# A change to a kernel

A Trainium2 kernel in Tile for eight cores. Each change is traced through the code before it is run; then its result is given, and at the end why.

## The inputs

From the reference program:

~~~python
kernel_name = 'mk_flamingo_gated_d1_seqx_r4_7540d6'
~~~

The reference program's inputs, by name, type and shape, before any split over the cores:

~~~text
x: bfloat16 [64, 128, 512]
ctx_512: bfloat16 [64, 128, 128]
g_xattn: bfloat16 [1]
g_ffn: bfloat16 [1]
L0_ffn_Wr: bfloat16 [512, 32]
L0_ffn_Wg: bfloat16 [32, 512, 352]
L0_ffn_Wu: bfloat16 [32, 512, 352]
L0_ffn_Wd: bfloat16 [32, 352, 512]
L0_ffn_Wsg: bfloat16 [512, 1408]
L0_ffn_Wsu: bfloat16 [512, 1408]
L0_ffn_Wsd: bfloat16 [1408, 512]
L0_ffn_Wse: bfloat16 [512, 1]
~~~

## The kernel

This version passes the check below. Parts that the changes do not touch are left out, as marked.

~~~python
import numpy as np
import concourse.bass as bass
import concourse.tile as tile
from concourse import mybir
BF = mybir.dt.bfloat16
F32 = mybir.dt.float32
ALU = mybir.AluOpType
ACTF = mybir.ActivationFunctionType
AX = mybir.AxisListType
ENG = mybir.EngineType
CORES = ("core_a", "core_b", "hbm")
NT = 8
EPS = 1e-5
BLOCKS = [[1], [2, 3], [4, 5], [0, 6], [7]]
LATE = (5, 6, 7, 0)
SPLIT = (7,)
HOP = 0.2
ATT = [1, 2, 3, 4, 0, 5, 6, 7]
TUNE = {
    "att": [0.0, 10.0, 20.0, 30.0, 40.0, 50.0, 60.0, 70.0], "ffn": [15.0, 35.0, 65.0, 75.0, 85.0],
    "kr": 0.0, "ln1": 0.0, "tr": 0.0, "sc": 0.0, "ex": 0.0, "av": 0.5, "nm": 0.0, "ln2": 0.0, "th": 0.0, "zp": 2.0,
    "fa": -100.0, "dp": 0.2, "moe": -60.0, "op": 0.0,
}
def input_shard_spec():
    return {
        "L0_ffn_Wg": (CORES, None, None),
        "L0_ffn_Wu": (CORES, None, None),
        "L0_ffn_Wd": (CORES, None, None),
    }
def _consts():
    c = np.zeros((128, 452), np.float32)
    c[:, 0:128] = np.eye(128)
    c[:, 128:256] = np.triu(np.ones((128, 128)), 1)
    c[:, 256:384] = 1.0
    c[:, 384:448] = np.arange(64)[None, :] - 2048.0
    even = (np.arange(128) // 16) % 2 == 0
    c[:, 448] = np.where(even, 0.25, 0.0)
    c[:, 449] = np.where(even, 0.0, 0.25)
    c[:, 450] = -0.5
    return c
ORDER = [
    314, 8, 5, 6, 0, 10, 11, 12, 13, 7, 1, 2, 9, 3, 4, 27, 19, 17, 28, 18, 26, 29, 30, 33, 22, 31, 32, 34, 61, 23, 43,
    20, 44, 24, 45, 46, 47, 25, 21, 62, 35, 48, 36, 63, 94, 49, 37, 67, 38, 162, 68, 60, 50, 39, 98, 99, 100, 40, 41,
    64, 65, 66, 42, 77, 51, 52, 78, 128, 79, 53, 80, 81, 54, 55, 69, 56, 82, 70, 132, 83, 340, 71, 134, 133, 315, 84,
    350, 341, 343, 316, 342, 345, 318, 351, 317, 72, 319, 355, 352, 344, 353, 346, 335, 95, 73, 354, 320, 356, 358,
    348, 347, 336, 96, 349, 357, 321, 330, 323, 359, 322, 325, 338, 97, 331, 324, 337, 101, 339, 326, 332, 365, 328,
    333, 327, 102, 74, 334, 366, 129, 103, 368, 57, 360, 104, 367, 130, 369, 105, 75, 106, 131, 76, 361, 329, 107,
    135, 362, 58, 363, 136, 111, 85, 364, 108, 112, 164, 163, 370, 113, 109, 114, 165, 115, 59, 86, 110, 166, 87, 145,
    119, 116, 371, 146, 212, 147, 117, 168, 372, 148, 88, 149, 170, 89, 14, 118, 167, 169, 137, 213, 90, 171, 138, 91,
    172, 139, 214, 92, 140, 120, 150, 141, 216, 373, 93, 151, 121, 217, 173, 218, 152, 142, 122, 174, 215, 123, 143,
    124, 175, 219, 144, 376, 220, 374, 176, 153, 154, 386, 377, 375, 177, 379, 378, 421, 380, 387, 155, 389, 388, 178,
    390, 401, 156, 422, 179, 424, 396, 402, 423, 404, 403, 180, 425, 426, 405, 397, 399, 229, 181, 398, 427, 391, 400,
    429, 428, 230, 430, 280, 231, 406, 232, 392, 381, 394, 393, 407, 409, 395, 408, 233, 182, 410, 382, 384, 221, 383,
    234, 183, 222, 385, 411, 223, 235, 184, 224, 284, 236, 125, 225, 197, 416, 286, 285, 126, 412, 185, 127, 414, 413,
    417, 226, 419, 246, 418, 186, 157, 420, 227, 415, 158, 187, 250, 228, 437, 251, 252, 237, 188, 238, 189, 431, 239,
    438, 190, 240, 439, 191, 192, 440, 241, 432, 242, 193, 159, 473, 160, 433, 161, 443, 474, 476, 441, 475, 434, 448,
    444, 446, 445, 447, 194, 449, 477, 15, 451, 247, 493, 442, 195, 248, 478, 435, 494, 496, 450, 196, 249, 453, 495,
    479, 452, 198, 253, 481, 480, 468, 454, 199, 497, 254, 436, 482, 456, 455, 255, 200, 469, 483, 471, 256, 203, 257,
    201, 470, 204, 258, 457, 488, 472, 205, 202, 484, 486, 206, 485, 458, 489, 209, 207, 259, 490, 491, 263, 210, 487,
    459, 492, 208, 260, 211, 461, 463, 264, 265, 266, 460, 640, 464, 261, 243, 466, 267, 465, 462, 467, 244, 641, 268,
    245, 262, 498, 269, 271, 270, 272, 273, 504, 499, 274, 500, 642, 501, 275, 505, 276, 643, 510, 644, 645, 647, 550,
    502, 511, 513, 648, 560, 512, 551, 503, 514, 553, 552, 554, 520, 646, 561, 563, 562, 655, 564, 521, 651, 523, 522,
    656, 524, 16, 653, 652, 525, 654, 506, 661, 526, 528, 507, 527, 664, 662, 529, 663, 515, 665, 666, 670, 516, 518,
    281, 667, 508, 671, 517, 282, 540, 672, 509, 668, 519, 669, 530, 541, 543, 542, 673, 544, 531, 283, 533, 532, 657,
    674, 555, 658, 534, 649, 556, 659, 558, 650, 557, 287, 660, 535, 559, 288, 675, 536, 538, 537, 277, 545, 676, 278,
    539, 279, 677, 546, 548, 297, 547, 678, 683, 549, 298, 681, 684, 682, 685, 299, 689, 686, 690, 691, 300, 687, 692,
    301, 679, 688, 289, 680, 302, 290, 567, 693, 303, 291, 292, 304, 694, 293, 294, 568, 295, 565, 569, 296, 570, 305,
    306, 695, 566, 307, 308, 571, 309, 696, 310, 572, 697, 613, 573, 614, 616, 583, 615, 574, 576, 623, 575, 584, 577,
    617, 608, 586, 585, 624, 626, 587, 618, 698, 625, 609, 627, 611, 598, 610, 619, 621, 612, 588, 620, 599, 622, 601,
    593, 600, 589, 602, 591, 311, 590, 578, 594, 312, 592, 596, 595, 603, 313, 579, 597, 581, 580, 699, 604, 606, 582,
    605, 607, 628, 700, 634, 629, 630, 635, 631, 636, 637, 632, 633, 638, 639,
]
class Op:
    def __init__(self, n, eng, dur, fn, deps, prio, acq, rel, lat):
        self.n, self.eng, self.dur, self.fn, self.deps, self.prio = n, eng, dur, fn, deps, prio
        self.acq, self.rel, self.lat, self.end = acq, rel, lat, None
class Sched:
    def __init__(self, pools):
        self.pools = {k: [0.0] * n for k, n in pools.items()}
        self.ops, self.slot = [], {}
    def add(self, eng, dur, fn, deps=(), prio=0.0, acq=(), rel=(), lat=0.0):
        op = Op(len(self.ops), eng, dur, fn, [d for d in deps if d is not None], prio, list(acq), list(rel), lat)
        self.ops.append(op)
        return op
    def run(self, fixed=None):
        holds, ends = {}, {}
        for op in self.ops:
            for k in op.rel:
                holds[k] = holds.get(k, 0) + 1
        free, todo, order = {}, list(self.ops), []
        given = [self.ops[i] for i in fixed] if fixed else None
        def start(op):
            if any(d.end is None for d in op.deps):
                return None
            t = free.get(op.eng, 0.0)
            for d in op.deps:
                t = max(t, d.end + d.lat + (HOP if d.eng != op.eng else 0.03))
            need = {}
            for key, names in op.acq:
                c = [(self.pools[p][i], p, i) for p in names for i in range(len(self.pools[p]))
                     if self.pools[p][i] is not None and (p, i) not in need.values()]
                if not c:
                    return None
                a, p, i = min(c, key=lambda x: x[0])
                need[key] = (p, i)
                t = max(t, a + HOP)
            return t, op, need
        while todo:
            if given:
                t, op, need = start(given[len(order)])
            else:
                per = {}
                for op in todo:
                    s = start(op)
                    if s:
                        per.setdefault(op.eng, []).append(s)
                best = []
                for c in per.values():
                    t0 = min(x[0] for x in c)
                    best.append(min((x for x in c if x[0] <= t0 + 0.05), key=lambda x: (x[1].prio, x[1].n)))
                t, op, need = min(best, key=lambda x: x[0])
            for key, (p, i) in need.items():
                self.pools[p][i] = None
                self.slot[key] = (p, i)
            warm = op.eng != "PE" or t >= 3.2
            op.start, op.end = t, t + op.dur * (1.0 if warm else 1.65)
            free[op.eng] = op.end
            for k in op.rel:
                holds[k] -= 1
                ends[k] = max(ends.get(k, 0.0), op.end)
                if holds[k] == 0 and k in self.slot:
                    p, i = self.slot[k]
                    self.pools[p][i] = ends[k]
            todo.remove(op)
            order.append(op)
        return order
def kernel(tc: tile.TileContext, ins: dict, outs: list) -> None:
    nc = tc.nc
    x, ctx = ins["x"], ins["ctx_512"]
    out = outs[0]
    table = nc.inline_tensor(_consts(), name="ctab")
    GROUP = [list(range(8))]
    from contextlib import ExitStack
    with ExitStack() as es:
        P1 = es.enter_context(tc.tile_pool(name="p1", bufs=1))
        PS = es.enter_context(tc.tile_pool(name="ps", bufs=1, space=bass.MemoryType.PSUM))
        pid_s = nc.sync.partition_id()
        pid_v = nc.vector.partition_id()
        xs = P1.tile([128, NT, 512], BF, name="xs")
        cx = P1.tile([128, NT, 128], BF, name="cx")
# ... lines 151 to 159 left out
        cf = P1.tile([128, 452], F32, name="cf")
        nc.scalar.dma_start(cf[:], table[:, :])
        gx = P1.tile([128, 2], BF, name="gx")
        nc.scalar.dma_start(gx[:, 0:1], ins["g_xattn"][:].partition_broadcast(128))
        nc.scalar.dma_start(gx[:, 1:2], ins["g_ffn"][:].partition_broadcast(128))
        wr = P1.tile([128, 4, 33], BF, name="wr")
        nc.scalar.dma_start(wr[:, :, 0:32], ins["L0_ffn_Wr"][:, :].rearrange("(c p) e -> p c e", p=128))
        nc.scalar.dma_start(wr[:, :, 32:33], ins["L0_ffn_Wse"][:, :].rearrange("(c p) e -> p c e", p=128))
        wsg = P1.tile([128, 4, 1408], BF, name="wsg")
        wsu = P1.tile([128, 4, 1408], BF, name="wsu")
        wsd = P1.tile([128, 11, 512], BF, name="wsd")
# ... lines 171 to 177 left out
        weg = P1.tile([128, 4, 4, 352], BF, name="weg")
        weu = P1.tile([128, 4, 4, 352], BF, name="weu")
        wed = P1.tile([128, 4, 3, 512], BF, name="wed")
# ... lines 181 to 190 left out
        ident = P1.tile([128, 128], BF, name="ident")
        nc.vector.tensor_copy(ident[:], cf[:, 0:128])
        tri = P1.tile([128, 128], BF, name="tri")
        nc.gpsimd.tensor_copy(tri[:], cf[:, 128:256])
        ones = P1.tile([128, 128], BF, name="ones")
        nc.gpsimd.tensor_copy(ones[:], cf[:, 256:384])
        nhalf = cf[:, 450:451]
        tg = P1.tile([128, 2], F32, name="tg")
        nc.scalar.activation(tg[:], gx[:], ACTF.Tanh)
        tgq = P1.tile([128, 2], F32, name="tgq")
        nc.vector.tensor_scalar(tgq[:, 0:1], tg[:, 1:2], 0.25, None, op0=ALU.mult)
        nc.vector.tensor_scalar(tgq[:, 1:2], tg[:, 1:2], 0.5, None, op0=ALU.mult)
        va = P1.tile([128, NT, 8, 17], BF, name="va")
        rtg = P1.tile([128, 1], F32, name="rtg")
# ... lines 205 to 207 left out
        okk = P1.tile([128, NT, 8, 1], F32, name="okk")
        okm = P1.tile([128, 1], F32, name="okm")
        xz = P1.tile([128, 512], F32, name="xz")
        h0 = P1.tile([128, 578], BF, name="h0")
        hT = [P1.tile([128, 4, 128 * len(js)], BF, name=f"hT{b}") for b, js in enumerate(BLOCKS)]
        sgg = P1.tile([128, NT], F32, name="sgg")
        g0 = P1.tile([128, 8, 578], BF, name="g0")
        rt = P1.tile([128, 8, 512], BF, name="rt")
        cnt = P1.tile([128, 33], F32, name="cnt")
        every = [P1.tile([128, 8, 512], BF, name=f"every{i}") for i in range(4)]
        thp = P1.tile([128, NT], F32, name="thp")
# ... lines 219 to 221 left out
        BANK = {"s": 0, "g": 4, "m": 6}
        def builder(sd, arrive, hold):
            st, early = {}, hold["early"]
            def ps(key, shape, dt=F32):
                p, i = sd.slot[key]
                t = PS.tile(shape, dt, name="bank", tag=f"b{BANK[p] + i}")
                st[key] = t
                return t
            def sb(key, shape, dt=BF):
                p, i = sd.slot[key]
                t = P1.tile(shape, dt, name=p, tag=f"{p}_{i}")
                st[key] = t
                return t
            def keys(lo, hi, pool, tag, prio):
# ... lines 236 to 238 left out
                def f1():
                    st["sq", lo] = P1.tile([128, n, 8, 16], F32, name="sq", tag=tag)
                    eng.tensor_tensor(st["sq", lo][:], c4, c4, op=ALU.mult)
                def f2():
                    n2 = P1.tile([128, n, 8], F32, name=f"n2{lo}")
                    nc.vector.tensor_reduce(n2[:], st["sq", lo][:], axis=AX.X, op=ALU.add)
                    nc.vector.tensor_scalar(okk[:, js].rearrange("t j k o -> t j (k o)"), n2[:], 200.0, None, op0=ALU.is_le)
# ... lines 246 to 249 left out
            def layernorm(tag, src, dsts, deps, prio, acq=(), dur=0.33, pool=False, halves=None):
                def f0():
                    b8 = st["b8", tag] = P1.tile([128, 14], F32, name=f"b8{tag}")
                    nc.vector.bn_stats(b8[:, 0:6], src[:, 0:256])
                def f1():
                    if halves is None:
                        b8 = P1.tile([128, 14], F32, name=f"b8{tag}")
# ... lines 257 to 267 left out
                def f2():
                    mv, rs = st["ln", tag]
                    nc.gpsimd.tensor_tensor(rs, rs, nhalf, op=ALU.pow)
                def f3():
                    mv, rs = st["ln", tag]
                    for dst in dsts():
                        (nc.gpsimd if pool else nc.vector).tensor_scalar(dst, src, mv[:, 0:1], rs, op0=ALU.subtract, op1=ALU.mult)
# ... lines 275 to 281 left out
            def attn(j, prio, kdep, z=False, slow=False, after=None):
                z = z or slow
                lead = j == 1 and not slow
                nq = 2 if z else 1
                okd, vad = kdep
                K = lambda *a: a + (j,)
                ov = {}
                def zt():
                    ov["elo"] = P1.tile([128, 2, 4, 4, 128], BF, name="elo_all", tag="ov0")
                    ov["nf"] = P1.tile([128, 512], F32, name="nf", tag="ov1")
                    ov["ef"] = P1.tile([128, 2, 512], F32, name="ef", tag="ov2")
                    o3 = P1.tile([128, 4, 512], BF, name="o3", tag="ov3")
                    ov["lo"], ov["hl"] = o3[:, 0], o3[:, 1].rearrange("p (c t) -> p c t", c=4)
                    ov["qt"] = o3[:, 2:4].rearrange("p n (c t) -> p n c t", c=4)
                def fkr():
                    kr = sb(K("kr"), [128, 8, 4, 16])
                    src = cx[:, j].rearrange("t (k d) -> t k d", d=16).unsqueeze(2).broadcast_to([128, 8, 4, 16])
                    if slow:
                        nc.gpsimd.tensor_copy(kr[:], src)
                    else:
                        (nc.vector if lead else nc.gpsimd).tensor_tensor(
                            kr[:], src, okk[:, j].unsqueeze(2).broadcast_to([128, 8, 4, 16]), op=ALU.mult)
                okr = sd.add("DVE" if lead else "POOL", 0.57 if lead else 1.0, fkr, [okd, arrive.get("cx"), after], prio + (0.5 if lead else TUNE["kr"]), acq=[(K("kr"), ["kr"])])
                def dst1():
                    xn = sb(K("xn"), [128, 512])
                    if z:
                        zt()
                        return [xn[:], ov["nf"][:]]
                    return [xn[:]]
# ... lines 311 to 314 left out
                def ftk():
                    sb(K("kt"), [128, 2, 4, 128])
                    kp = ps(K("ktp"), [128, 4, 128], BF)
                    krv = st[K("kr")][:].rearrange("t k g d -> t (k g d)")
                    for c in range(4):
                        nc.tensor.transpose(kp[:, c], krv[:, 128 * c:128 * c + 128], ident[:])
# ... lines 321 to 323 left out
                def ftq():
                    if not z:
                        ov["qt"] = sb(K("qt"), [128, 1, 4, 128])[:]
                    qp = ps(K("qtp"), [128, nq, 4, 128], BF)
                    for n, src in enumerate((st[K("xn")][:], ov["lo"]) if z else (st[K("xn")][:],)):
                        for c in range(4):
                            nc.tensor.transpose(qp[:, n, c], src[:, 128 * c:128 * c + 128], ident[:])
# ... lines 331 to 333 left out
                for g in range(2):
                    def fsc(g=g):
                        sp = [ps(K("s", g, i), [128, 4, 128]) for i in range(4)]
                        for cc_ in range(2):
                            for par in range(2):
                                for n in range(nq):
                                    for i in range(4):
                                        r = slice(32 * i, 32 * i + 32)
                                        k_, q_ = st[K("kt")][r, par, 2 * g + cc_], ov["qt"][r, n, 2 * g + cc_]
                                        if slow:
                                            k_, q_ = q_, k_
                                        nc.tensor.matmul(sp[i][:, 2 * cc_ + par], k_, q_, start=n == 0, stop=n == nq - 1,
                                                         tile_position=(32 * i, 0))
                    osc = sd.add("PE", 0.37 * nq, fsc, [oe0, oe1, oqe], prio + TUNE["sc"], acq=[(K("s", g, i), ["s", "g", "m"] if lead and g else ["s"]) for i in range(4)],
                                 rel=[K("kt"), K("qt")])
                    exs = []
                    for i in range(4):
                        acq = [(K("e", g), ["e"])] if i == 0 else []
                        def first(g=g, i=i):
                            if i == 0:
                                sb(K("e", g), [128, 4, 4, 128])
                        eb = lambda i=i: ov["ef"][:, i % 2].rearrange("p (h t) -> p h t", h=4)
                        if slow:
                            def fex(g=g, i=i, first=first, eb=eb):
                                first()
                                sp = st[K("s", g, i)]
                                mx = P1.tile([128, 4, 1], F32, name="mx")
# ... lines 361 to 363 left out
                                eh = P1.tile([128, 2, 4, 128], BF, name="eh", tag="a_0")
                                nc.vector.tensor_copy(eh[:, 0], eb())
                                nc.vector.tensor_tensor(eh[:, 1], eb(), eh[:, 0], op=ALU.subtract)
                                etp = PS.tile([128, 2, 4, 128], BF, name="etp", tag="b4")
# ... lines 368 to 373 left out
                        else:
                            def fex(g=g, i=i, first=first, eb=eb):
                                first()
                                nc.scalar.activation(st[K("e", g)][:, i], st[K("s", g, i)][:], ACTF.Exp)
                                if z:
                                    nc.scalar.activation(eb(), st[K("s", g, i)][:], ACTF.Exp)
                            prev = [exs[-1]] if exs else []
                            if z and len(prevz) >= 2:
                                prev.append(prevz[-2])
                            o = sd.add("ACT", 0.48 * nq, fex, [osc] + prev, prio + TUNE["ex"], acq=acq, rel=[K("s", g, i)])
# ... lines 384 to 390 left out
                    def fav(g=g):
                        av = ps(K("av", g), [128, 16, 17])
                        for i in range(4):
                            for cc_ in range(2):
                                for par in range(2):
                                    hd = 8 * cc_ + 2 * i + par
                                    for n in range(nq):
                                        ex = (ov["elo"][:, g] if n else st[K("e", g)])[:, i, 2 * cc_ + par]
                                        nc.tensor.matmul(av[:, hd], ex, va[:, j, 4 * g + hd // 4], start=n == 0, stop=n == nq - 1)
                    oav = sd.add("PE", 0.38 * nq, fav, exs + [vad], prio + (TUNE["av"] if g == 0 else 0), acq=[(K("av", g), ["m"])], rel=[K("e", g)])
                    def fnm(g=g):
                        av = st[K("av", g)]
                        rc = P1.tile([128, 16, 1], F32, name="rc")
                        nc.vector.reciprocal(rc[:], av[:, :, 16:17])
                        rc2 = rc
                        if z:
                            rc2 = P1.tile([128, 16, 1], F32, name="rc2")
                            nc.vector.tensor_scalar(rc2[:], rc[:], tg[:, 0:1], None, op0=ALU.mult)
                        tm = sb(K("tm", g), [128, 16, 16], F32)
                        nc.vector.tensor_tensor(tm[:], av[:, :, 0:16], rc2[:].broadcast_to([128, 16, 16]), op=ALU.mult)
                    onm = sd.add("DVE", 0.75 if z else 0.6, fnm, [oav], prio + TUNE["nm"], acq=[(K("tm", g), ["tm"])], rel=[K("av", g)])
                    def fad(g=g):
                        xo = xz[:] if z else xs[:, j]
                        gs = slice(256 * g, 256 * g + 256)
                        (nc.vector if lead else nc.gpsimd).tensor_tensor(
                            xo[:, gs], st[K("tm", g)][:].rearrange("s h d -> s (h d)"), xs[:, j, gs], op=ALU.add)
                    adds.append(sd.add("DVE" if lead else "POOL", 0.35 if lead else 0.63, fad, [onm], prio + TUNE["nm"], rel=[K("tm", g)]))
                def dst2():
                    if z:
                        return [h0[:, 0:512], ov["nf"][:]]
                    return [sb(K("h"), [128, 512])[:]]
                oh = layernorm(f"2_{j}", xz[:] if z else xs[:, j], dst2, adds, prio + TUNE["ln2"], halves=adds, acq=[(K("h"), ["h"])], dur=0.8 if z else 0.33)
                hv = lambda: h0[:, 0:512] if z else st[K("h")][:]
                blk, pos = next((b, js.index(j)) for b, js in enumerate(BLOCKS) if j in js)
                if slow:
                    blk, pos = 0, 0
                hs = hT[blk][:, :, 128 * pos:128 * pos + 128]
                def fth():
                    hp = ps(K("htp"), [128, 4, 128], BF)
                    for c in range(4):
                        nc.tensor.transpose(hp[:, c], hv()[:, 128 * c:128 * c + 128], ident[:])
# ... lines 432 to 436 left out
                    def ftl():
                        hp = ps(K("hlp"), [128, 4, 128], BF)
                        for c in range(4):
                            nc.tensor.transpose(hp[:, c], ov["lo"][:, 128 * c:128 * c + 128], ident[:])
                    otl = sd.add("PE", 0.3, ftl, [ol2], prio, acq=[(K("hlp"), ["m"])])
                    ohl = sd.add("DVE", 0.33, lambda: nc.vector.tensor_copy(ov["hl"], st[K("hlp")][:]), [otl], prio, rel=[K("hlp")])
                def fzp():
                    zp = ps(K("zp"), [128, 33])
                    if z:
                        for n, hh in enumerate((hs, ov["hl"])):
                            for c in range(4):
                                nc.tensor.matmul(zp[:], hh[:, c], wr[:, c], start=n + c == 0, stop=n + c == 4)
                    else:
                        for c in range(4):
                            nc.tensor.matmul(zp[:, 32:33], hs[:, c], wr[:, c, 32:33], start=c == 0, stop=c == 3)
                ozp = sd.add("PE", 0.09 * nq, fzp, [ohs, ohl, arrive["wr"]], prio + TUNE["zp"], acq=[(K("zp"), ["m"])])
                def fth2():
                    nc.scalar.activation(thp[:, j:j + 1], st[K("zp")][:, 32:33], ACTF.Tanh, scale=0.5)
# ... lines 455 to 457 left out
                if z:
                    def fr1():
                        lg = P1.tile([128, 32], F32, name="lg")
                        nc.vector.tensor_copy(lg[:], st[K("zp")][:, 0:32])
                        t8 = P1.tile([128, 8], F32, name="t8")
                        nc.vector.max(t8[:], lg[:])
                        nm = P1.tile([128, 1], F32, name="nm")
                        nc.vector.tensor_scalar(nm[:], t8[:, 0:1], -1.0, None, op0=ALU.mult)
                        st["rt"] = (lg, t8, nm)
                    def fr2():
                        lg, t8, nm = st["rt"]
                        pe = P1.tile([128, 32], F32, name="pe")
                        nc.scalar.activation(pe[:], lg[:], ACTF.Exp, bias=nm[:])
                        st["pe"] = pe
                    def fr3():
                        lg, t8, nm = st["rt"]
                        nc.vector.tensor_scalar(h0[:, 544:576], lg[:], t8[:, 3:4], None, op0=ALU.is_ge)
                        pm_ = P1.tile([128, 32], F32, name="pm_")
                        nc.vector.tensor_tensor(pm_[:], st["pe"][:], h0[:, 544:576], op=ALU.mult)
                        sm = P1.tile([128, 1], F32, name="sm")
                        nc.vector.reduce_sum(sm[:], pm_[:], axis=AX.X)
                        rv = P1.tile([128, 1], F32, name="rv")
                        nc.vector.reciprocal(rv[:], sm[:])
                        nc.vector.tensor_scalar(h0[:, 512:544], pm_[:], rv[:], None, op0=ALU.mult)
                        if not slow:
                            nc.vector.tensor_reduce(okm[:], okk[:].rearrange("t j k o -> t (j k o)"), axis=AX.X, op=ALU.min)
                            nc.vector.tensor_scalar(h0[:, 576:577], okm[:], -1.0, 1.0, op0=ALU.mult, op1=ALU.add)
# ... lines 485 to 489 left out
            def emit(j, yk, cs, dep, prio):
                ev = every[(j - 1) % 4]
                def fbc():
                    c = hold["cc"]
                    sem = c.sems[hold["n"]]
                    hold["n"] += 1
                    c.remote_dma_broadcast_einops(ev[:, :, cs], st[yk][:, cs], remote_sem=sem, repeat="R p f -> S p R f")
                    c.wait_inc(sem, 16, acquire=[ev[:, :, cs]])
                def fst():
                    nc.sync.dma_start(out[8 * j:8 * j + 8, :, cs].rearrange("r t c -> t r c"), ev[:, :, cs])
# ... lines 500 to 503 left out
                o = sd.add("DMA", 3.18 * part, nop, [o], prio, lat=1.0)
                if j not in LATE:
                    early.append(o)
            def ffn(b, js, deps, gates, prio, held_js=(0,), gpool=("g",)):
                n = 128 * len(js)
                B = lambda *a: a + (b, js[0])
                outs_a = []
                for f in range(11):
                    def fgu(f=f):
                        gu = ps(B("gu", f), [128, 2, 256])
                        for k, w in enumerate((wsg, wsu)):
                            for c in range(4):
                                nc.tensor.matmul(gu[:, k, 0:n], w[:, c, 128 * f:128 * f + 128], hT[b][:, c, 0:n], start=c == 0, stop=c == 3)
                    o = sd.add("PE", 8 * n / 1950, fgu, deps + [arrive["w1" if f < 3 else "w2"]], prio + f * 0.01,
                               acq=[(B("gu", f), gpool)])
                    def fta(f=f):
                        t = sb(B("t", f), [128, 256])
                        nc.scalar.activation(t[:, 0:n], st[B("gu", f)][:, 0, 0:n], ACTF.Tanh, scale=0.5)
                    ot = sd.add("ACT", 0.05 + n * 0.00084, fta, [o], TUNE["fa"] + prio * 0.01, acq=[(B("t", f), ["t"])])
                    def fp(f=f):
                        p = sb(B("p", f), [128, 256])
                        nc.vector.scalar_tensor_tensor(p[:, 0:n], st[B("t", f)][:, 0:n], 1.0, st[B("gu", f)][:, 0, 0:n], op0=ALU.add, op1=ALU.mult)
                    op = sd.add("DVE", 0.07 + n * 0.00105, fp, [ot], TUNE["fa"] + prio * 0.01, acq=[(B("p", f), ["p"])], rel=[B("gu", f), B("t", f)])
                    copy = True
                    ou = None
                    if copy:
                        def fu(f=f):
                            u = sb(B("u", f), [128, 256])
                            nc.scalar.copy(u[:, 0:n], st[B("gu", f)][:, 1, 0:n])
                        ou = sd.add("ACT", 0.05 + n * 0.00084, fu, [o, ot], TUNE["fa"] + prio * 0.01, acq=[(B("u", f), ["u"])], rel=[B("gu", f)])
                    def fa(f=f, copy=copy):
                        if f == 0:
                            sb(B("a"), [128, 11, 256])
                        src = st[B("u", f)][:, 0:n] if copy else st[B("gu", f)][:, 1, 0:n]
                        (nc.gpsimd if f % 2 else nc.vector).tensor_tensor(st[B("a")][:, f, 0:n], st[B("p", f)][:, 0:n], src, op=ALU.mult)
                    oa = sd.add("POOL" if f % 2 else "DVE", 0.1 + n * 0.00195 if f % 2 else 0.07 + n * 0.00052, fa, [op, ou] + outs_a[:1], TUNE["fa"] + prio * 0.01,
                                acq=[(B("a"), ["a"])] if f == 0 else [], rel=[B("p", f), B("u", f) if copy else B("gu", f)])
                    outs_a.append(oa)
                last = None
                held = {}
                for q, j in enumerate(js):
                    cuts = (0, 256, 512) if j in SPLIT and j not in held_js else (0, 512)
                    yk = ("y", j)
                    for k in range(len(cuts) - 1):
                        cs = slice(cuts[k], cuts[k + 1])
                        def fdp(q=q, cs=cs, k=k):
                            dp = ps(B("dp", q, k), [128, cs.stop - cs.start])
                            for f in range(11):
                                nc.tensor.matmul(dp[:], st[B("a")][:, f, 128 * q:128 * q + 128], wsd[:, f, cs], start=f == 0, stop=f == 10)
# ... lines 553 to 558 left out
                            def fy(q=q, cs=cs, k=k, j=j, yk=yk):
                                if k == 0:
                                    sb(yk, [128, 512])
                                nc.vector.scalar_tensor_tensor(st[yk][:, cs], st[B("dp", q, k)][:], sgg[:, j:j + 1], xs[:, j, cs], op0=ALU.mult, op1=ALU.add)
# ... lines 563 to 567 left out
            def moe(dep, held, prio, prev=None, j=0):
                def fg():
                    c = hold["cc"]
                    sem = c.sems[hold["n"]]
                    hold["n"] += 1
                    c.remote_dma_broadcast_einops(g0[:], h0[:], remote_sem=sem, repeat="R p f -> S p R f")
                    c.wait_inc(sem, 16, acquire=[g0[:]])
                og = sd.add("POOL", 0.95, fg, [dep], prio, lat=0.15)
                og = sd.add("DMA", 3.3, nop, [og], prio, lat=0.8)
                T = {}
                def tile_(name, shape, dt=BF, tag=None):
                    T[name] = P1.tile(shape, dt, name=name, tag=tag or name)
                    return T[name]
                def f1():
                    mo, wo, cu = tile_("mo", [128, 8, 4]), tile_("wo", [128, 8, 4]), tile_("cu", [128, 8, 4])
                    nc.vector.tensor_copy(mo[:], g0[:, :, bass.ds(544 + pid_v * 4, 4)])
                    nc.vector.tensor_copy(wo[:], g0[:, :, bass.ds(512 + pid_v * 4, 4)])
                    nc.vector.memset(cu[:, 0], 0.0)
                    for i in range(1, 8):
                        nc.vector.tensor_tensor(cu[:, i], cu[:, i - 1], mo[:, i - 1], op=ALU.add)
                o1 = sd.add("DVE", 1.6, f1, [og], prio)
                def f2():
                    pp = ps(("pp",), [128, 8, 4])
                    nc.tensor.matmul(pp[:].rearrange("p i e -> p (i e)"), tri[:], T["mo"][:].rearrange("p i e -> p (i e)"), start=True, stop=False)
                    nc.tensor.matmul(pp[:].rearrange("p i e -> p (i e)"), ones[:], T["cu"][:].rearrange("p i e -> p (i e)"), start=False, stop=True)
                o2 = sd.add("PE", 0.45, f2, [o1], prio, acq=[(("pp",), ["m"])])
                def f3():
                    qs = tile_("qs", [128, 32, 1], F32)
                    qs3 = qs[:].rearrange("p (i e) o -> p i (e o)", e=4)
                    nc.vector.scalar_tensor_tensor(qs3, T["mo"][:], -2048.0, st[("pp",)][:], op0=ALU.mult, op1=ALU.add)
                    if prev is not None:
                        po = tile_("po", [128, 1, 4], F32)
                        nc.vector.tensor_copy(po[:, 0], prev[:, bass.ds(pid_v * 4, 4)])
                        nc.vector.tensor_tensor(qs3, qs3, po[:].broadcast_to([128, 8, 4]), op=ALU.add)
                    tile_("dm", [128, 32, 64], BF, "ov2")
# ... lines 603 to 605 left out
                    def f4(k=k):
                        nc.vector.tensor_tensor(T["dm"][:, 8 * k:8 * k + 8], T["qs"][:, 8 * k:8 * k + 8].broadcast_to([128, 8, 64]),
                                                cf[:, 384:448].unsqueeze(1).broadcast_to([128, 8, 64]), op=ALU.is_equal)
                    dms.append(sd.add("DVE", 0.6, f4, [o3], prio))
                dmv = lambda: T["dm"][:].rearrange("t (i e) p -> t i (e p)", e=4)
                def fcp():
                    cp = ps(("cp",), [128, 33])
                    for i in range(8):
                        nc.tensor.matmul(cp[:], ones[:], g0[:, i, 544:577], start=i == 0, stop=i == 7)
                def fce():
                    if prev is None:
                        nc.vector.tensor_copy(cnt[:], st[("cp",)][:])
                    else:
                        nc.vector.tensor_tensor(cnt[:, 0:32], cnt[:, 0:32], st[("cp",)][:, 0:32], op=ALU.add)
# ... lines 620 to 623 left out
                    def fxe(k=k):
                        if k == 0:
                            tile_("xy", [128, 2048], BF, "ov3")
                        xp = ps(("xp", k), [128, 2, 256])
                        for c2 in range(2):
                            c = 2 * k + c2
                            for i in range(8):
                                nc.tensor.matmul(xp[:, c2], g0[:, i, 128 * c:128 * c + 128], dmv()[:, i], start=i == 0, stop=i == 7)
# ... lines 632 to 634 left out
                def fwp():
                    wp = ps(("wp",), [128, 2, 4])
                    for hf in range(2):
                        for i in range(8):
                            nc.tensor.matmul(wp[:, hf], dmv()[:, i, 128 * hf:128 * hf + 128], T["wo"][:, i], start=i == 0, stop=i == 7)
                def fws():
                    ws = tile_("ws", [128, 2], F32)
                    for hf in range(2):
                        for q in range(2):
                            r = slice(64 * q, 64 * q + 64)
                            nc.vector.tensor_scalar(ws[r, hf:hf + 1], st[("wp",)][r, hf, 2 * hf + q:2 * hf + q + 1], tgq[r, 1:2], None, op0=ALU.mult)
# ... lines 646 to 649 left out
                    def fdt(hf=hf):
                        if hf == 0:
                            tile_("dt", [128, 2, 8, 128], BF, "ov1")
                        tp = ps(("tp", hf), [128, 8, 128], BF)
                        for i in range(8):
                            nc.tensor.transpose(tp[:, i], dmv()[:, i, 128 * hf:128 * hf + 128], ident[:])
# ... lines 656 to 658 left out
                for e in range(4):
                    def feg(e=e):
                        xe = T["xy"][:, 0:1024].rearrange("p (c s) -> p c s", c=4)
                        if e == 0:
                            tile_("ea", [128, 4, 3, 64], BF, "ov4")
                        gp = ps(("gp", e), [128, 2, 3, 64])
                        for k, w in enumerate((weg, weu)):
                            for f in range(3):
                                m = 128 if f < 2 else 96
                                for c in range(4):
                                    nc.tensor.matmul(gp[0:m, k, f], w[:, e, c, 128 * f:128 * f + m], xe[:, c, 64 * e:64 * e + 64], start=c == 0, stop=c == 3)
                    PARTS = ((128, slice(0, 2)), (96, slice(2, 3)))
                    def fet(e=e):
                        et = tile_(f"et{e % 2}", [128, 3, 64])
                        for m, fs in PARTS:
                            nc.scalar.activation(et[0:m, fs], st[("gp", e)][0:m, 0, fs], ACTF.Tanh, scale=0.5)
                    def fep(e=e):
                        ep, et, gp = tile_(f"ep{e % 2}", [128, 3, 64]), T[f"et{e % 2}"], st[("gp", e)]
                        for m, fs in PARTS:
                            nc.vector.scalar_tensor_tensor(ep[0:m, fs], et[0:m, fs], 1.0, gp[0:m, 0, fs], op0=ALU.add, op1=ALU.mult)
                            nc.vector.tensor_tensor(T["ea"][0:m, e, fs], ep[0:m, fs], gp[0:m, 1, fs], op=ALU.mult)
                    o = sd.add("PE", 0.92, feg, xes + [arrive["we"], fe], prio + 0.1 * e, acq=[(("gp", e), ["m"])])
                    fe = fe or o
                    o = sd.add("ACT", 0.27, fet, [o] + eas[-2:-1], prio + 0.1 * e)
                    eas.append(sd.add("DVE", 0.93, fep, [o], prio + 0.1 * e, rel=[("gp", e)]))
                yes = []
                for hf in range(2):
                    def fye(hf=hf):
                        yp = ps(("yp", hf), [128, 512])
                        for q in range(2):
                            for f in range(3):
                                m = 128 if f < 2 else 96
                                nc.tensor.matmul(yp[64 * q:64 * q + 64], T["ea"][0:m, 2 * hf + q, f], wed[0:m, 2 * hf + q, f], start=f == 0, stop=f == 2)
# ... lines 692 to 696 left out
                    def fop(i=i):
                        if i == 0:
                            tile_("pt", [128, 8, 512], BF, "ov0")
                        op_ = ps(("op", i), [128, 512])
                        for hf in range(2):
                            nc.tensor.matmul(op_[:], T["dt"][:, hf, i], T["xy"][:, 1024 + 512 * hf:1536 + 512 * hf], start=hf == 0, stop=hf == 1)
# ... lines 703 to 708 left out
                def fa2a():
                    c = hold["cc"]
                    sem = c.sems[hold["n"]]
                    hold["n"] += 1
                    c.remote_dma_broadcast_einops(rt[:], T["pt"][:], remote_sem=sem, rearrange="R p S f -> S p R f")
                    c.wait_inc(sem, 16, acquire=[rt[:]])
                oa = sd.add("POOL", 0.95, fa2a, pts, prio, lat=0.15)
                oa = sd.add("DMA", 2.9, nop, [oa], prio, lat=0.8)
                def fsm():
                    sp_ = ps(("sum",), [128, 512])
                    for i in range(8):
                        nc.tensor.matmul(sp_[:], ident[:], rt[:, i], start=i == 0, stop=i == 7)
                osm = sd.add("PE", 2.1, fsm, [oa], prio, acq=[(("sum",), ["m"])])
                yk = ("y", j)
                def ffin():
                    y = sb(yk, [128, 512])
                    nc.vector.tensor_tensor(y[:], st[("sum",)][:], xz[:], op=ALU.add)
                o = sd.add("DVE", 0.62, ffin, [osm, held], prio, acq=[(yk, ["y"])], rel=[("sum",)])
                emit(j, yk, slice(0, 512), o, prio)
            prevz = []
            return keys, attn, ffn, moe
        def at(sd, t):
            o = sd.add("X%g" % t, t, lambda: None)
            return o
        def unfilled(dst):
            mn = P1.tile([128, 1], F32, name="mn")
            nc.vector.tensor_reduce(mn[:], cnt[:, 0:32], axis=AX.X, op=ALU.min)
            fl = P1.tile([128, 1], F32, name="fl")
            nc.vector.tensor_scalar(fl[:], mn[:], 64.0, None, op0=ALU.is_lt)
            nc.vector.tensor_tensor(dst, fl[:], cnt[:, 32:33], op=ALU.add)
        shared = [g0[:], rt[:]]
        evs = [e[:] for e in every]
        hold = {"n": 0, "early": [], "sw": None}
        with ExitStack() as cs_:
            def enter(outs_, n):
                cm = tc.collective(replica_groups=GROUP, shared_outs=outs_, sems=n)
                hold["cm"], hold["cc"], hold["n"] = cm, cm.__enter__(), 0
            def switch():
                hold["cm"].__exit__(None, None, None)
                enter([*shared, *evs], 6)
            enter([*shared, *evs], 6)
            sd = Sched(pools)
            arrive = {("cx", 1): at(sd, 2.3), ("cx", 2): at(sd, 4.6), ("cx", 0): at(sd, 4.9), "wr": at(sd, 5.6), "w1": at(sd, 9.0), "w2": at(sd, 15.0), "wsd": at(sd, 19.5), "we": at(sd, 36.0)}
            for j, t in ((1, 1.9), (2, 5.3), (3, 20.0), (4, 23.5), (0, 24.0), (5, 33.0), (6, 33.0), (7, 33.0)):
                arrive["x", j] = at(sd, t)
            hold["sw"] = sd.add("POOL", 2.5, switch, [], -70)
            zz = P1.tile([128, 128], BF, name="zz", tag="t_0")
            nc.gpsimd.memset(zz[:], 0.0)
            spun = PS.tile([128, 128], F32, name="bank", tag="b5")
            keys, attn, ffn, moe = builder(sd, arrive, hold)
            k1 = keys(1, 2, False, "ov1", 0)
            k2 = keys(2, 8, True, "ov2", 3)
            k0 = keys(0, 1, True, "ov1", 5)
            for o in k0:
                o.deps.append(k1[0])
            res = {}
            for n, j in enumerate(ATT):
                kd = k1 if j == 1 else k0 if j == 0 else k2
                if j == 0:
                    kd = (sd.add("DVE", 0.0, lambda: None, [k0[0], k2[0]]), k0[1])
                res[j] = attn(j, TUNE["att"][n], kd, z=j == 0, after=res[ATT[n - 2]][3] if n > 1 else None)
            dma0 = sd.add("DMA", 36.0, nop, [], -1000)
            held = None
            for b, js in enumerate(BLOCKS):
                hd = ffn(b, js, [res[j][0] for j in js], [res[j][1] for j in js], TUNE["ffn"][b],
                         gpool=("g", "m", "s") if b >= 3 else ("g", "m"))
                held = hd.get(0, held)
            moe(res[0][2], held, TUNE["moe"])
            hold["sw"].deps.extend(hold["early"])
            with tc.manual_schedule(engines={ENG.PE, ENG.Activation, ENG.DVE, ENG.Pool, ENG.SP}):
                pe, spin = -1.2, True
                for op in sd.run(ORDER):
                    if op.eng == "PE":
                        spin = spin and op.start < 20.0 and not any(q[0] == "gu" for q, _ in op.acq)
                        for _ in range(int((op.start - pe - 0.3) / (0.107 if op.start < 3.4 else 0.066)) if spin else 0):
                            nc.tensor.matmul(spun[:], zz[:], zz[:], start=True, stop=True)
                        pe = op.end
                    op.fn()
                gi = P1.tile([128, 2], mybir.dt.int32, name="gi")
                unfilled(gi[:, 0:1])
                flag = nc.values_load(gi[0:1, 0:1], min_val=0, max_val=2048)
            hold["cm"].__exit__(None, None, None)
        print("estimate", max(o.end for o in sd.ops))
        with tc.If(flag > 0):
            for j in range(NT):
                if j == 0:
                    nc.vector.tensor_copy(gi[:, 1:2], cnt[:, 32:33])
                else:
                    unfilled(gi[:, 1:2])
                go = nc.values_load(gi[0:1, 1:2], min_val=0, max_val=2048)
                with tc.If(go > 0):
                    if j == 0:
                        nc.vector.memset(cnt[:, 0:32], 0.0)
                    nc.gpsimd.memset(va[:, j, :, 16:17], 1.0)
                    nc.sync.dma_start(xs[:, j], xr[:, j])
                    with tc.collective(replica_groups=GROUP, shared_outs=[*shared, *evs], sems=3) as c2:
                        sd = Sched(pools)
                        zero = at(sd, 0.0)
                        arrive = dict.fromkeys(["cx", "wr", "w1", "w2", "wsd", "we", ("x", j)], zero)
                        keys, attn, ffn, moe = builder(sd, arrive, {"cc": c2, "n": 0, "early": [], "sw": None})
                        r = attn(j, 0.0, (None, None), slow=True)
                        hd = ffn(0, [j], [r[0]], [r[1]], 10.0, held_js=(j,))
                        moe(r[2], hd[j], 5.0, prev=cnt, j=j)
                        for op in sd.run():
                            op.fn()
~~~

## The check

Each version is built for the chip and then run in the instruction-level simulator with its race detector on. The run must end, and the outputs must be finite and agree with the reference within bounds. A version can fail by a data race, a semaphore race, a deadlock, NaN or inf, wrong values, a read of memory that it has not written, or a refusal by the build. The simulator fills memory that was never written with NaN and refuses most reads of bytes that still belong to an earlier tile. Tile gives a tile its slot at its first write; tiles of one tag take their slots in the order in which the code first writes them, while other ready work may be reordered; a deadlock over slots is found when the kernel is built.

## Change 1, to the kernel above

~~~diff
--- before.py
+++ after.py
@@ -11,13 +11,13 @@
 CORES = ("core_a", "core_b", "hbm")
 NT = 8
 EPS = 1e-5
-BLOCKS = [[1], [2, 3], [4, 5], [0, 6], [7]]
+BLOCKS = [[1], [2, 3], [0, 4], [5, 6], [7]]
 LATE = (5, 6, 7, 0)
 SPLIT = (7,)
 HOP = 0.2
-ATT = [1, 2, 3, 4, 0, 5, 6, 7]
+ATT = [1, 2, 3, 0, 4, 5, 6, 7]
 TUNE = {
-    "att": [0.0, 10.0, 20.0, 30.0, 40.0, 50.0, 60.0, 70.0], "ffn": [15.0, 35.0, 65.0, 75.0, 85.0],
+    "att": [0.0, 10.0, 20.0, 30.0, 40.0, 50.0, 60.0, 70.0], "ffn": [15.0, 35.0, 55.0, 75.0, 85.0],
     "kr": 0.0, "ln1": 0.0, "tr": 0.0, "sc": 0.0, "ex": 0.0, "av": 0.5, "nm": 0.0, "ln2": 0.0, "th": 0.0, "zp": 2.0,
     "fa": -100.0, "dp": 0.2, "moe": -60.0, "op": 0.0,
 }
@@ -39,36 +39,36 @@
     c[:, 450] = -0.5
     return c
 ORDER = [
-    314, 8, 5, 6, 0, 10, 11, 12, 13, 7, 1, 2, 9, 3, 4, 27, 19, 17, 28, 18, 26, 29, 30, 33, 22, 31, 32, 34, 61, 23, 43,
-    20, 44, 24, 45, 46, 47, 25, 21, 62, 35, 48, 36, 63, 94, 49, 37, 67, 38, 162, 68, 60, 50, 39, 98, 99, 100, 40, 41,
-    64, 65, 66, 42, 77, 51, 52, 78, 128, 79, 53, 80, 81, 54, 55, 69, 56, 82, 70, 132, 83, 340, 71, 134, 133, 315, 84,
-    350, 341, 343, 316, 342, 345, 318, 351, 317, 72, 319, 355, 352, 344, 353, 346, 335, 95, 73, 354, 320, 356, 358,
-    348, 347, 336, 96, 349, 357, 321, 330, 323, 359, 322, 325, 338, 97, 331, 324, 337, 101, 339, 326, 332, 365, 328,
-    333, 327, 102, 74, 334, 366, 129, 103, 368, 57, 360, 104, 367, 130, 369, 105, 75, 106, 131, 76, 361, 329, 107,
-    135, 362, 58, 363, 136, 111, 85, 364, 108, 112, 164, 163, 370, 113, 109, 114, 165, 115, 59, 86, 110, 166, 87, 145,
-    119, 116, 371, 146, 212, 147, 117, 168, 372, 148, 88, 149, 170, 89, 14, 118, 167, 169, 137, 213, 90, 171, 138, 91,
-    172, 139, 214, 92, 140, 120, 150, 141, 216, 373, 93, 151, 121, 217, 173, 218, 152, 142, 122, 174, 215, 123, 143,
-    124, 175, 219, 144, 376, 220, 374, 176, 153, 154, 386, 377, 375, 177, 379, 378, 421, 380, 387, 155, 389, 388, 178,
-    390, 401, 156, 422, 179, 424, 396, 402, 423, 404, 403, 180, 425, 426, 405, 397, 399, 229, 181, 398, 427, 391, 400,
-    429, 428, 230, 430, 280, 231, 406, 232, 392, 381, 394, 393, 407, 409, 395, 408, 233, 182, 410, 382, 384, 221, 383,
-    234, 183, 222, 385, 411, 223, 235, 184, 224, 284, 236, 125, 225, 197, 416, 286, 285, 126, 412, 185, 127, 414, 413,
-    417, 226, 419, 246, 418, 186, 157, 420, 227, 415, 158, 187, 250, 228, 437, 251, 252, 237, 188, 238, 189, 431, 239,
-    438, 190, 240, 439, 191, 192, 440, 241, 432, 242, 193, 159, 473, 160, 433, 161, 443, 474, 476, 441, 475, 434, 448,
-    444, 446, 445, 447, 194, 449, 477, 15, 451, 247, 493, 442, 195, 248, 478, 435, 494, 496, 450, 196, 249, 453, 495,
-    479, 452, 198, 253, 481, 480, 468, 454, 199, 497, 254, 436, 482, 456, 455, 255, 200, 469, 483, 471, 256, 203, 257,
-    201, 470, 204, 258, 457, 488, 472, 205, 202, 484, 486, 206, 485, 458, 489, 209, 207, 259, 490, 491, 263, 210, 487,
-    459, 492, 208, 260, 211, 461, 463, 264, 265, 266, 460, 640, 464, 261, 243, 466, 267, 465, 462, 467, 244, 641, 268,
-    245, 262, 498, 269, 271, 270, 272, 273, 504, 499, 274, 500, 642, 501, 275, 505, 276, 643, 510, 644, 645, 647, 550,
-    502, 511, 513, 648, 560, 512, 551, 503, 514, 553, 552, 554, 520, 646, 561, 563, 562, 655, 564, 521, 651, 523, 522,
-    656, 524, 16, 653, 652, 525, 654, 506, 661, 526, 528, 507, 527, 664, 662, 529, 663, 515, 665, 666, 670, 516, 518,
-    281, 667, 508, 671, 517, 282, 540, 672, 509, 668, 519, 669, 530, 541, 543, 542, 673, 544, 531, 283, 533, 532, 657,
-    674, 555, 658, 534, 649, 556, 659, 558, 650, 557, 287, 660, 535, 559, 288, 675, 536, 538, 537, 277, 545, 676, 278,
-    539, 279, 677, 546, 548, 297, 547, 678, 683, 549, 298, 681, 684, 682, 685, 299, 689, 686, 690, 691, 300, 687, 692,
-    301, 679, 688, 289, 680, 302, 290, 567, 693, 303, 291, 292, 304, 694, 293, 294, 568, 295, 565, 569, 296, 570, 305,
-    306, 695, 566, 307, 308, 571, 309, 696, 310, 572, 697, 613, 573, 614, 616, 583, 615, 574, 576, 623, 575, 584, 577,
-    617, 608, 586, 585, 624, 626, 587, 618, 698, 625, 609, 627, 611, 598, 610, 619, 621, 612, 588, 620, 599, 622, 601,
-    593, 600, 589, 602, 591, 311, 590, 578, 594, 312, 592, 596, 595, 603, 313, 579, 597, 581, 580, 699, 604, 606, 582,
-    605, 607, 628, 700, 634, 629, 630, 635, 631, 636, 637, 632, 633, 638, 639,
+    314, 8, 5, 6, 0, 10, 11, 12, 13, 7, 1, 2, 9, 3, 4, 27, 19, 17, 28, 18, 26, 29, 30, 33, 20, 31, 32, 34, 61, 35, 43,
+    36, 25, 44, 21, 62, 45, 23, 22, 46, 63, 47, 24, 67, 94, 128, 37, 48, 68, 38, 49, 60, 98, 39, 50, 99, 40, 100, 41,
+    64, 65, 42, 66, 51, 69, 52, 70, 71, 53, 72, 54, 73, 55, 74, 56, 77, 75, 335, 78, 129, 315, 336, 338, 350, 79, 337,
+    76, 316, 340, 318, 351, 317, 80, 330, 85, 319, 81, 339, 365, 352, 353, 331, 333, 345, 354, 366, 332, 341, 95, 368,
+    360, 334, 346, 348, 367, 96, 347, 361, 320, 349, 369, 363, 362, 57, 343, 97, 321, 325, 364, 58, 342, 59, 101, 344,
+    323, 322, 326, 134, 324, 102, 328, 355, 135, 136, 111, 327, 356, 130, 82, 358, 178, 112, 113, 179, 131, 114, 115,
+    132, 180, 116, 357, 103, 133, 104, 117, 105, 83, 137, 118, 106, 359, 181, 107, 182, 84, 138, 183, 86, 139, 329,
+    184, 108, 87, 140, 370, 109, 88, 110, 141, 14, 119, 142, 120, 89, 143, 371, 90, 185, 121, 144, 91, 186, 372, 122,
+    92, 123, 145, 124, 373, 93, 146, 376, 147, 151, 377, 379, 378, 381, 152, 212, 380, 213, 374, 125, 396, 382, 153,
+    126, 384, 214, 375, 127, 416, 383, 154, 215, 385, 406, 397, 155, 399, 398, 417, 400, 419, 148, 418, 407, 420, 409,
+    408, 421, 156, 149, 410, 411, 150, 157, 422, 424, 423, 158, 426, 163, 425, 412, 195, 159, 414, 413, 427, 219, 391,
+    429, 428, 196, 415, 220, 197, 430, 246, 160, 392, 198, 393, 401, 394, 161, 199, 395, 250, 402, 162, 200, 251, 252,
+    187, 403, 386, 404, 164, 188, 405, 189, 201, 216, 165, 190, 218, 202, 217, 166, 387, 191, 169, 167, 389, 221, 388,
+    168, 192, 390, 222, 437, 193, 223, 224, 194, 225, 203, 204, 229, 205, 438, 170, 230, 280, 206, 226, 231, 171, 232,
+    227, 439, 172, 233, 175, 207, 173, 228, 174, 208, 440, 284, 176, 286, 285, 443, 237, 177, 209, 483, 444, 446, 210,
+    445, 478, 640, 484, 447, 15, 441, 211, 486, 247, 458, 479, 641, 481, 485, 248, 487, 453, 480, 459, 249, 461, 482,
+    460, 253, 454, 234, 462, 254, 456, 488, 455, 457, 235, 442, 255, 489, 431, 236, 491, 490, 256, 642, 492, 257, 258,
+    259, 238, 643, 432, 239, 263, 448, 644, 240, 264, 433, 646, 265, 241, 647, 449, 260, 242, 434, 463, 450, 451, 261,
+    266, 452, 648, 243, 267, 468, 262, 645, 464, 466, 244, 465, 268, 469, 467, 651, 471, 271, 269, 435, 470, 270, 245,
+    436, 472, 655, 272, 652, 473, 656, 273, 653, 274, 474, 476, 475, 477, 275, 654, 493, 276, 661, 494, 496, 495, 670,
+    497, 662, 663, 516, 277, 506, 517, 278, 519, 518, 279, 667, 507, 509, 508, 541, 510, 668, 520, 669, 551, 542, 544,
+    543, 664, 545, 552, 554, 553, 526, 665, 555, 666, 521, 527, 529, 528, 671, 530, 500, 672, 522, 524, 523, 525, 673,
+    501, 536, 281, 502, 674, 657, 282, 537, 503, 539, 511, 538, 658, 283, 540, 287, 512, 659, 288, 514, 513, 546, 660,
+    515, 675, 504, 547, 549, 548, 649, 676, 531, 505, 550, 650, 677, 532, 534, 685, 533, 678, 556, 535, 686, 681, 557,
+    559, 683, 558, 682, 560, 297, 16, 684, 689, 298, 567, 690, 299, 300, 301, 691, 568, 289, 692, 302, 569, 290, 687,
+    303, 291, 688, 570, 679, 304, 292, 561, 680, 293, 693, 694, 571, 294, 562, 295, 498, 563, 296, 572, 305, 306, 695,
+    499, 307, 308, 564, 309, 696, 310, 697, 623, 311, 573, 624, 312, 626, 625, 608, 698, 313, 574, 576, 565, 583, 575,
+    609, 577, 627, 618, 611, 610, 584, 586, 612, 598, 585, 619, 587, 621, 578, 620, 599, 601, 622, 588, 600, 579, 566,
+    602, 581, 613, 580, 699, 589, 582, 591, 593, 590, 614, 592, 616, 603, 615, 594, 617, 596, 595, 604, 597, 606, 605,
+    607, 628, 700, 634, 629, 630, 635, 631, 636, 637, 632, 633, 638, 639,
 ]
 class Op:
     def __init__(self, n, eng, dur, fn, deps, prio, acq, rel, lat):
~~~

### Trace

1. The diff, in order.
 - `BLOCKS` goes from `[4, 5], [0, 6]` to `[0, 4], [5, 6]`. It touches the `hT` columns, the `ffn` groups and the `held` op.
 - `ATT` places sequence 0 before 4. This renumbers the ops of j=0 and j=4 and moves the `after` links.
 - `TUNE["ffn"][2]` goes from 65 to 55, a priority only.
 - `ORDER` is replaced. It fixes the order in which instructions are written, and through `sd.run(ORDER)` also the choice of slots: `b0` to `b7` in PSUM and the `p_i` tags in SBUF.

2. Op numbers are needed to read `ORDER`.
 - The eight first `at` ops are 0-7, the `x` arrivals 8-15, and `hold["sw"]` is 16. Three `keys` calls at three ops each give 17-25.
 - A plain attention has 34 ops: kr, three for the first layernorm, `ftk` with two evacuations, `ftq` with one, twice eight for the heads, four for the second layernorm, and five at the end.
 - That puts j=1 at 26-59, j=2 at 60-93 and j=3 at 94-127. In the new version j=0 takes 128-177 (128 is the joining DVE op) and j=4 takes 178-211. j=5, 6, 7 fill 212-313, and 314 is `dma0`, which agrees with the head of `ORDER`.
 - The blocks start at 315, 376, 443, 506 and 573, and `moe` starts at 640.

3. Does `BLOCKS` break the columns of `hT`? `blk, pos = next((b, js.index(j)) ...)` gives j=0 block 2 position 0, and j=4 block 2 position 1. `hT[2]` has 256 columns, and `fdp` uses the same q. In `ffn`, j=0 is still in `held_js`, and `held = hd.get(0, held)` takes it from block 2. This closes.

4. Do the collective's semaphores run out?
 - Before op 16 the calls are `fg` (640) and the emits of j=1 to 4, the last being 502. That is 5 of 6.
 - After op 16 come j=5 (563), j=6 (569), two halves of j=7 (630, 636), the exchange (693) and j=0 (697), which is 6 of 6.
 - In the new list 640 and 505 stand before 16, while 563, 569 and 693 stand after it. Both groups fit `enter([*shared, *evs], 6)`.

5. Does `every[(j - 1) % 4]` collide? j=4 and j=0 share `every[3]`. j=4 is emitted before the switch and 697 after it, and `hold["sw"].deps.extend(hold["early"])` keeps them apart. `LATE` still names 0.

6. Do the `ov` tags still follow one another? The sq tile of `k2` is on `ov2` and is read by 21. The joining op 128 depends on `k0[0]` and `k2[0]`, and the list has 21, then 24, then 128. The moe tiles on `ov0` to `ov3` follow `fg`, which depends on the end of j=0. This closes on those dependences.

7. PSUM banks for the first sequence come next. With `BANK = {"s": 0, "g": 4, "m": 6}`, the pool s covers b0-b3, g covers b4-b5 and m covers b6-b7. For j=1 the numbers are: 30 `ftk`, 33 `ftq`, 35 `fsc` for g=0, 36-39 its exponentials, 40 `fav`, 43 `fsc` for g=1, and 44-47 its exponentials.

 The pool rule is `["s", "g", "m"] if lead and g else ["s"]`, and j=1 is `lead`. So op 35 can take only s, while op 43 can take any pool.

8. The old order reads `61, 23, 43, 20, 44, 24, 45, 46, 47, 25, 21, 62, 35`. Op 43 comes first. All four s slots are at 0.0, and `min(c, key=lambda x: x[0])` takes the first of equals, so 43 gets b0-b3. Op 35 stands after 44-47, which release those banks. No score tile of j=1 reaches g.

9. The new order reads `61, 35, 43, 36, 25, 44, 21, 62, 45, 23, 22, 46, 63, 47, 24, 67`. Op 35 comes first and sets all four s slots to `None`. Op 43 is next, and nothing has released s, since 36 is later. Its four tiles must come from g and m. The g slots are still 0.0, while m served the transposes if their hidden `acq` names m. In either case four tiles over the four slots b4-b7 take all of them, b5 included.

10. Who else owns b5? Before the schedule stands `spun = PS.tile([128, 128], F32, name="bank", tag="b5")`. It is written by the warm-up `nc.tensor.matmul(spun[:], zz[:], zz[:], ...)`. This tile is not known to `Sched`, whose pool shows slot g1 as free.

 Does the warm-up stop before op 43? The condition is `spin = spin and op.start < 20.0 and not any(q[0] == "gu" ...)`. Op 43 has keys `("s", 1, i, 1)`, so spin stays true. The first gu ops, 335 and 315, come far later in the list.

11. Is any warm-up matmul written after op 43? The ops between 43 and 67 are exponentials (36, 44-47), keys ops (21-25) and layernorm ops (62, 63), none of them on PE. Op 67 is `ftq` of j=2 (60 kr, 61-63, 64-66, 67), the next PE op.
 - The list order holds starts in rising time on the whole, and 67 stands behind 46 and 47.
 - The banks b4-b7 are held by 43, and b0-b3 by 35 (only 36 has run). If 67 draws on m, as its place suggests, it waits for 46 or 47. Those follow 36, 44 and 45 on ACT at 0.48 each.
 - From the end of 43 that is at least 3 × 0.48 = 1.44, plus hops. The formula gives about (1.6 - 0.3) / 0.066, near 20 matmuls into `spun`.

 The line that sets the acq of 67 is left out. Even without it, other PE gaps remain before the first gu: `fav` 40 needs 36-39, and 37 stands behind 47 in the list.

12. What is the consequence? `spun` got b5 at its first write, in the gap before the first transposes. Op 43's tile with tag `b5` needs that slot at its first write, so it waits until every access of `spun` is done. Later accesses of `spun` are PE matmuls written after 43, and `tc.manual_schedule` includes `ENG.PE`, so they cannot go ahead of 43. Op 43 waits for the release, and the release waits for instructions behind 43 on the same queue. That is a cycle on every schedule. In the old order the first b5 tile in this phase is a gu tile, and spin goes false at exactly that op, before any more `spun` writes.

13. The remaining place is the slot of `a` for block 2, which is now held until 498. Block 4's first `fa` (577) is listed after 498, and the pool tracks it. The pool sizes are left out, and nothing printed shows a fault.

14. Weighing: steps 3 to 6 close on printed lines. Steps 9 to 12 give a cycle over bank b5 between the g=1 scores of j=1 and the warm-up tile. It is fixed by the list and so comes ahead of any possible fault. The forecast is that the build finds a deadlock over the slot of tag `b5`.

Verdict before the run: it deadlocks (chance of passing: 7 in 100).

### Result

The version deadlocked.

~~~text
concourse.bass_interp.DeadlockException: Deadlock detected!
Tile bank_337 (needed by I-341, InstMatmult from kernel.py::345) is waiting for a slot of tag 'b5' of pool 'ps' (bufs=1); all of that tag's slots are held by bank_189.
If the tiles on a line above must be live at the same time, raise bufs= for their tag or give some of them another tag.
Core 0, ins I-342, InstMatmult from kernel.py::345 deadlocked waiting for instruction I-341, InstMatmult from kernel.py::345 to start in instruction I-342
Core 0, ins I-343, InstMatmult from kernel.py::345 deadlocked waiting for instruction I-342, InstMatmult from kernel.py::345 to start in instruction I-343
Core 0, ins I-348, InstMatmult from kernel.py::345 deadlocked waiting for instruction I-344, InstMatmult from kernels/tile_own_c
~~~

## Trying a fix

Steps 9 to 12 found it. bank_337, written by I-341, is likely the b5 score tile of op 43, and the holder bank_189 is likely `spun`; the message names no code tile and is cut. A repair must end the warm-up at the first op assigned slot ("g", 1).

~~~diff
--- before.py
+++ after.py
@@ -780,5 +780,5 @@
                 for op in sd.run(ORDER):
                     if op.eng == "PE":
-                        spin = spin and op.start < 20.0 and not any(q[0] == "gu" for q, _ in op.acq)
+                        spin = spin and op.start < 20.0 and not any(q[0] == "gu" or sd.slot[q] == ("g", 1) for q, _ in op.acq)
                         for _ in range(int((op.start - pe - 0.3) / (0.107 if op.start < 3.4 else 0.066)) if spin else 0):
                             nc.tensor.matmul(spun[:], zz[:], zz[:], start=True, stop=True)
~~~

`sd.run(ORDER)` fills `sd.slot` before the loop, so spin turns false at op 43, before its matmuls, and no write of `spun` stands behind the b5 tile. The `gu` test stays and still protects `t_0`, which `zz` holds. No space or semaphore count changes. The remaining risk is a second fault in the new list, hidden by a deadlock this early; the dependences of the trace make that unlikely. Chance of passing: 84 in 100.

The patched version passed the check.

The run confirms that ending the warm-up at the first op on b5 cures the deadlock and that no second fault stood behind it; the patched version was not run on a chip. It gives up the warm-up matmuls after op 43. "A repair must end the warm-up" is too strict: an `ORDER` that brings no tile to b5 before the last warm-up matmul would remove the cycle too. "still protects `t_0`" is wrong for this `ORDER`: `spin` is already false before any `gu` op. The word "likely" for the holder was a guess that the pass bears out.

## Why change 1 failed

The deciding rule comes from the message and the code: a tag with one buffer gives its slot to a new tile only after the last use of the old one, and `tc.manual_schedule` fixes the order of the PE instructions. A last use that stands behind the new tile's first write in that order can never be reached.

Before the change, op 43 stood ahead of 35 and took the s slots, so no tile came to b5 while `spin` was still true. The allocator itself gave no protection, because `spun` is not among the tiles that `Sched` tracks.

On a chip. The build stops while the instructions are being ordered, so no program exists and nothing reaches a chip.

The trace in hindsight. The forecast was right, and steps 8 to 12 decided it. The message and the patched version settle the doubt of step 11, whether a warm-up matmul follows op 43. Step 11 rested on the left-out acq of op 67 and on estimated gaps. Step 2 inferred op counts behind left-out lines, and step 13 left the pool sizes open.

Step 12 is wrong in one side remark, that in the old order spin goes false at exactly the op of the first b5 tile. The first `gu` op of the old list is 340, and with both g slots still at 0.0, since by step 8 no score tile of j=1 reaches g, `min` gives it the first of them, which is b4. Op 315, the next `gu` op, takes b5, so spin is already false by then. The forecast does not rest on this remark.

To carry over. When a fixed order of ops also drives a slot allocator, look for tiles that the allocator does not track, here `spun` on `b5`. Replay the allocator over all ops up to the last use of such a tile, and check that none of them is given its slot while a use of it is still to come.
